# A change to a kernel

A Trainium2 kernel in raw Bass. Each change is traced through the code before it is run; then its result is given, and at the end why.

## The inputs

From the reference program:

~~~python
kernel_name = 'mk_gnn_resnorm_d4_gnn_r64_5759e9'
~~~

The reference program's inputs, by name, type and shape:

~~~text
x: float32 [100000, 32]
src: int32 [25000]
dst: int32 [25000]
edge_attr3_2x32: float32 [25000, 2, 32]
edge_attr_3: float32 [25000, 3]
edge_attr_32: float32 [25000, 32]
edge_weight: float32 [25000]
L0_gnn_w1: float32 [1, 64]
L0_gnn_b1: float32 [64]
L0_gnn_w2: float32 [64, 384]
L0_gnn_b2: float32 [384]
L2_gnn_W1: float32 [96, 64]
L2_gnn_b1: float32 [64]
L2_gnn_W2: float32 [64, 32]
L2_gnn_b2: float32 [32]
L3_gnn_W1: float32 [32, 32]
L3_gnn_b1: float32 [32]
L3_gnn_W2s: float32 [32, 64]
L3_gnn_b2s: float32 [64]
L3_gnn_W2d: float32 [32, 64]
L3_gnn_b2d: float32 [64]
L3_gnn_attn: float32 [1, 2, 32]
~~~

## The kernel

This version passes the check below. Parts that the changes do not touch are left out, as marked.

~~~python
from contextlib import ExitStack
from functools import partial
from math import pi, sqrt
import concourse.bass as bass
from concourse import mybir
N_NODES, FEAT = 100000, 32
N_EDGES = 25000
P = 128
T = -(-N_EDGES // P)
E_PAD = P * T
FULL = N_EDGES // T
EVEN = FULL // 16 * 16
# ... lines 13 to 19 left out
HEADS, HF = 2, 64
# ... lines 21 to 26 left out
ENDS = 8
# ... lines 28 to 34 left out
SLOTS_IN_WINDOW = 16
# ... lines 36 to 39 left out
GATHER_CHUNK = 28
# ... lines 41 to 73 left out
def gnn_kernel(nc, x, src, dst, r_feat, rel, turned_attr, edge_weight, w1, b1, w2, b2,
# ... lines 75 to 77 left out
    with ExitStack() as ctx:
# ... lines 79 to 100 left out
        A_tmp, tmp_wide = edge_rows(tmp_words, FEAT), edge_rows(tmp_words, FEAT + 1)
        work = sb("work", [P, T, HF])
        work_flat = work[:].rearrange("p t f -> p (t f)")
        tmp_flat = tmp_words[:, 0:T * FEAT]
        def flat(ap):
            return ap.rearrange("p a b -> p (a b)")
        def carver(of):
            at = [0]
            def carve(parts, *dims, dt=f32):
                n = 1
                for d in dims:
                    n *= d
                words = n if dt in (f32, i32) else n // 2
                view = of[0:parts, at[0]:at[0] + words]
                at[0] += words
                assert at[0] <= of.shape[1]
                if dt is not f32:
                    view = view.bitcast(dt)
                if len(dims) == 2:
                    view = view.rearrange("p (a b) -> p a b", b=dims[1])
                if len(dims) == 3:
                    view = view.rearrange("p (a b c) -> p a b c", b=dims[1], c=dims[2])
                return view
            return carve
        src_i = tmp_words[:, T * FEAT:T * (FEAT + 1)].bitcast(i32)
        dst_i = sb("dst_i", [P, T], i32)
        nxt_i = sb("nxt_i", [P, T], i32)
        pos_i = sb("pos_i", [P, T], i32)
        out_i = sb("out_i", [P, T], i32)
        ew = msg_words[:, T * FEAT:T * (FEAT + 1) + 4]
        dst_f = sb("dst_f", [P, T])
        is_last = sb("is_last", [P, T])
        not_last = sb("not_last", [P, T])
        same = sb("same", [P, T])
        same_pen = sb("same_pen", [P, T])
        in_first = sb("in_first", [P, T])
        in_first_pen = sb("in_first_pen", [P, T])
        in_final = sb("in_final", [P, T])
        joined_pen = sb("joined_pen", [P, ENDS])
        dinv = sb("dinv", [P, T])
        stat = sb("stat", [P, T])
        std = sb("std", [P, T])
        r3 = sb("r3", [P, T])
        small = sb("small", [P, 4, T])
        small2 = sb("small2", [P, 4, T])
        idx_short = nxt_i
        idx_next = sb("idx_next", [P, T], i32)
        out_short = sb("out_short", [P, T], i32)
        same_short, in_first_short, dinv_short = small[:, 1, :], small[:, 2, :], small[:, 3, :]
        n_short = sb("n_short", [1, 1], i32)
        n_short2 = sb("n_short2", [1, 1], i32)
        end_column, edges_in, ends_row = (r3[:, FEW * k:FEW * (k + 1)] for k in range(3))
        same2, in_first2, dinv2, idx2, out2 = dst_f, r3, dinv, idx_next, nxt_i
        row_base = sb("row_base", [P, 1])
        n_ends = sb("n_ends", [1, 1], i32)
        n_long, most_edges = sb("n_long", [1, 1], i32), sb("most_edges", [P, 1])
        ident = sb("ident", [P, P])
        ones = sb("ones", [P, 32])
        eps_t, one_eps, two_eps, three_eps = (sb(name, [P, 1]) for name in ("eps_t", "one_eps", "two_eps", "three_eps"))
        rows = sb("rows", [32, 8, P])
        diag = sb("diag", [P, P])
        slot_key, slot_ones = diag[:, 0:FEW], diag[:, FEW:2 * FEW]
        seam_state = sb("seam_state", [32, P])
        seam_shift = sb("seam_shift", [32, P])
        carry = sb("carry", [P, 32])
        carried = sb("carried", [P, ENDS, 32])
        end_col = sb("end_col", [P, 32])
        w2_rows = sb("w2fold", [P, PATHS])
        w2fold = w2_rows[0:HID0 + 1, :]
        w1col = sb("w1col", [HID0 + 1, 1])
        b1col = sb("b1col", [HID0 + 1, 1])
        gw2_rows = sb("gw2", [P, 2 * HF])
        gw2 = gw2_rows[0:HF + 1, :]
        gtmp = sb("gtmp", [HF + 1, HF])
        attn_rep = sb("attn_rep", [P, HF])
        gw1 = sb("gw1", [P, P])
        gw3_rows = sb("gw3", [P, FEAT])
        gw3 = gw3_rows[0:HF + 1, :]
        gb1 = sb("gb1", [P, FEAT])
        gb1c = sb("gb1c", [P, FEAT])
# ... lines 181 to 187 stand in the diff
        banks = [all_banks[:, b, :] for b in range(8)]
        def node_products(i, w):
            return banks[2 + i % NODE_DEEP * 2 + w]
        loaded_dst, loaded_src, loaded_edges = sem("loaded_dst"), sem("loaded_src"), sem("loaded_edges")
        loaded_w, pads_ready = sem("loaded_w"), sem("pads_ready")
        pool_seq, consts_ready, dve_seq = sem("pool_seq"), sem("consts_ready"), sem("dve_seq")
        src_rows = [sem(f"src_rows_{c}") for c in range(CHUNKS)]
        dst_rows = [sem(f"dst_rows_{c}") for c in range(CHUNKS)]
        pos_rows = sem("pos_rows")
        x_loaded, x_stored = [sem(f"x_loaded_{k}") for k in range(X_SLOTS)], [sem(f"x_stored_{k}") for k in range(XP_SLOTS)]
        node_pos_in, x_copied = sem("node_pos_in"), sem("x_copied")
        var_ready, std_ready = sem("var_ready"), sem("std_ready")
        centered, squared = sem("centered"), sem("squared")
        source_ready = sem("source_ready")
        ends_ready, ends_turned = sem("ends_ready"), sem("ends_turned")
        carry_ready, carry_turned = sem("carry_ready"), sem("carry_turned")
        onehots_ready, onehots_used = sem("onehots_ready"), sem("onehots_used")
        digits_ready, lo_seq, lo_ready = sem("digits_ready"), sem("lo_seq"), sem("lo_ready")
        count_copied, pos_f_ready = sem("count_copied"), sem("pos_f_ready")
        counted, summed = sem("counted"), sem("summed")
        pos_turned, pos_int, pos_stored = sem("pos_turned"), sem("pos_int"), sem("pos_stored")
        weights_folded, cw_done = sem("weights_folded"), sem("cw_done")
        ew_turned, ew_copied, ew_stored = sem("ew_turned"), sem("ew_copied"), sem("ew_stored")
        ew_in = [sem(f"ew_in_{k}") for k in range(EW_SLOTS)]
        hid_ready, radial_ready, radial_used = sem("hid_ready"), sem("radial_ready"), sem("radial_used")
        table_ready, table_stored = sem("table_ready"), sem("table_stored")
        gather_ok = sem("gather_ok")
        msg_cleared = sem("msg_cleared")
        zeros_stored, count_ready, count_turned = sem("zeros_stored"), sem("count_ready"), sem("count_turned")
        short_ready = sem("short_ready")
        few_done, more_done, rest_done = sem("few_done"), sem("more_done"), sem("rest_done")
        hop_done, hop_rest = sem("hop_done"), sem("hop_rest")
        first_hop_ready, first_hop_out = sem("first_hop_ready"), sem("first_hop_out")
        sums2_in = [sem(f"sums2_in_{c}") for c in range(CHUNKS)]
        short_in = sem("short_in")
        acc_ready = sem("acc_ready")
        sums_in = [sem(f"sums_in_{c}") for c in range(CHUNKS)]
        n_loaded = [sem(f"n_loaded_{s}") for s in range(SLOTS)]
        n_turned, n_xt, n_mm = sem("n_turned"), sem("n_xt"), sem("n_mm")
        n_bank, seam_taken = sem("n_bank"), sem("seam_taken")
        n_var, n_std, n_z, n_zsq, n_out = sem("n_var"), sem("n_std"), sem("n_z"), sem("n_zsq"), sem("n_out")
        n_stored = [sem(f"n_stored_{s}") for s in range(SLOTS)]
        cleared = sem("cleared")
        mlp_in, maxima_taken = sem("mlp_in"), sem("maxima_taken")
        e_cat, e_turned, e_catT = sem("e_cat"), sem("e_turned"), sem("e_catT")
        e_h, e_hT, e_v, e_vused = sem("e_h"), sem("e_hT"), sem("e_v"), sem("e_vused")
        a_cat, a_turned, a_catT, a_mm = sem("a_cat"), sem("a_turned"), sem("a_catT"), sem("a_mm")
        a_act, a_used = sem("a_act"), sem("a_used")
        window_rows = [[sem(f"window_rows_{k}_{s}") for s in range(SLOTS)] for k in (3, 4)]
        wide_rows, wide_in = sem("wide_rows"), sem("wide_in")
        rf_in = [sem(f"rf_in_{s}") for s in range(SLOTS)]
        exp_req, exp_done = sem("exp_req"), sem("exp_done")
        res_mm, res_used = sem("res_mm"), sem("res_used")
        w_ready, w_exp = sem("w_ready"), sem("w_exp")
        msg_ready, msg_turned, msg_T = sem("msg_ready"), sem("msg_turned"), sem("msg_T")
        msg_mm, msg_out = sem("msg_mm"), sem("msg_out")
        f_centered, f_squared, f_var, f_std = sem("f_centered"), sem("f_squared"), sem("f_var"), sem("f_std")
        prod_used, node_seq, a_weighed = sem("prod_used"), sem("node_seq"), sem("a_weighed")
        a_leaky = sem("a_leaky")
        final_ready, scattered = sem("final_ready"), sem("scattered")
        run_ready, first_sums = sem("run_ready"), sem("first_sums")
        cv = carver(msg_words[:, 0:T * FEAT])
        hi_hot = cv(P, HIST_SLOTS * 2, HI, dt=f16)
        rel_t = cv(P, T, 3)
        cv = carver(A_sum[:].rearrange("p t f -> p (t f)"))
        lo_hot = cv(P, HIST_SLOTS * 2, P, dt=f16)
        lo_far = cv(P, HIST_SLOTS, P, dt=f16)
        cv = carver(work_flat)
        iota16 = cv(P, HI, dt=f16)
        hid_rows = cv(P, PAIRS_DEEP, 2 * P)
        hidT = hid_rows[0:HID0 + 1]
        prod = cv(P, 4, 640)
        path_sums = cv(P, GATHER_CHUNK, 40)
        ff = cv(P, GATHER_CHUNK, 16)
        g5_words = cv(P, GATHER_CHUNK, 80)
        g5 = g5_words.rearrange("p t (i k v) -> p t i k v", i=5, k=2)
        vec_a = cv(P, GATHER_CHUNK, 24)
        ew_rows = flat(prod)[:, 0:2 * P].rearrange("p (b e) -> p b e", b=2)
        x_in = cv(P, X_SLOTS, D_ROWS, FEAT)
        cv = carver(A_sum[:].rearrange("p t f -> p (t f)"))
# ... lines 268 to 276 left out
        kept, run, before, run_end, spare = cv(P, T), cv(P, T), cv(P, T), cv(P, T), cv(P, TOP)
# ... lines 278 to 325 left out
        cat3 = cv(P, SLOTS, 4, HF + 1)
        cat3_rows = cv(P, SLOTS, 4 * P)
        catT3 = cat3_rows[0:HF + 1]
        rf = cv(P, SLOTS, 4, HF)
        leaky = cv(P, SLOTS, 4, HF)
        first_rows, msgT = cv(P, ENDS, HF), cv(P, GATHER_CHUNK * FEAT)
# ... lines 332 to 354 left out
        def pipeline(eng, *steps, after={}, loop=False, head=0):
            lag = len(steps) - 1
            def turn(i, parity):
                for k, step in enumerate(steps):
                    if step is None or isinstance(i, int) and not 0 <= i - k < QUADS:
# ... lines 360 to 443 left out
        def _(sp):
# ... lines 445 to 462 left out
            sp.dma_start(wide[:, 0:T * FEAT], flat(A_dst[:])).then_inc(zeros_stored, 16)
# ... lines 464 to 468 left out
            for to, of in (
                (w2raw[0:HID0, :], w2), (w2raw[HID0:HID0 + 1, :], b2.rearrange(row, a=1)),
                (w1col[0:HID0, :], w1[0, :].rearrange(col, b=1)), (b1col[0:HID0, :], b1.rearrange(col, b=1)),
                (gw2[0:32, 0:HF], g_w2s), (gw2[0:32, HF:2 * HF], g_w2s), (gw2[32:64, HF:2 * HF], g_w2d),
                (gw2[HF:HF + 1, 0:HF], g_b2s.rearrange(row, a=1)),
                (gw2[HF:HF + 1, HF:2 * HF], g_b2s.rearrange(row, a=1)),
                (gtmp[HF:HF + 1, :], g_b2d.rearrange(row, a=1)),
# ... lines 476 to 524 left out
            sp.wait_ge(table_ready, parts_until(1))
            with sp.If(n > FEW):
                sp.dma_start(tables[1].rearrange(main3, t=T), tmp_wide).then_inc(table_stored, 16)
            with sp.Else():
                sp.dma_start(tables[1].rearrange(main3, t=T)[:, 0:FEW, :], tmp_wide[:, 0:FEW, :]).then_inc(table_stored, 16)
            n2 = sp.value_load(n_short2[0:1, 0:1], min_val=0, max_val=T)
            node_chunks(sp, load_nodes, ahead[1], ahead[2], False)
            sp.wait_ge(table_ready, parts_until(2))
            with sp.If(n2 > FEWEST2):
                sp.dma_start(tables[2].rearrange(main3, t=T), A_msg).then_inc(table_stored, 16)
            with sp.Else():
                sp.dma_start(tables[2].rearrange(main3, t=T)[:, 0:FEW2, :], A_msg[:, FEW:FEW + FEW2, :]).then_inc(table_stored, 16)
            node_chunks(sp, load_nodes, ahead[2], ahead[3], True)
            sp.wait_ge(first_hop_out, 16 * FEWEST)
            sp.wait_ge(short_in, 4)
            sp.wait_ge(acc_ready, 1)
            for c in range(CHUNKS):
                sp.dma_start(chunk(A_msg, c), chunk(edge_sums.rearrange(main3, t=T), c)).then_inc(sums_in[c], 16)
            sp.wait_ge(hop_done, 16 * FEWEST2 * 3)
            sp.wait_ge(short_in, 5)
            for c in range(CHUNKS):
                sp.dma_start(chunk(A_tmp, c), chunk(edge_sums2.rearrange(main3, t=T), c)).then_inc(sums2_in[c], 16)
            exchange(3, A_dst)
            for slot in range(SLOTS):
                sp.wait_ge(n_stored[slot], 16 * (D_CHUNKS // 2 + 1))
            sp.dma_start(mlp_words, mlp_weights).then_inc(mlp_in, 16)
            sp.dma_start(turned_rows, turned_attr).then_inc(mlp_in, 16)
            exchange(4, A_dst, LAST_PIECES)
            edges = r_feat.rearrange("e h f -> e (h f)")
            def load_rf(q, slot, rest_row):
                sp.wait_ge(a_used, q + 1)
                for a, b in PIECES:
                    sp.dma_start(rf[a:b, slot], edges[a * T:b * T, :].rearrange("(p t) f -> p t f", t=T)
                                 [:, bass.ds(q * 4, 4), :]).then_inc(rf_in[slot], 16)
                sp.dma_start(rf[FULL:P, slot], edges[bass.ds(rest_row, 4), :].rearrange("(p t) f -> p t f", p=1)
                             ).then_inc(rf_in[slot], 16)
            true_quads = REST // 4
            assert REST % 4 == 0 and true_quads % 2 == 1 and QUADS % 2 == 1
            for i in range(true_quads // 2):
                for slot in range(SLOTS):
                    load_rf(i * 2 + slot, slot, i * 8 + (FULL * T + 4 * slot))
            load_rf(true_quads - 1, 0, N_EDGES - 4)
            load_rf(true_quads, 1, 0)
            for i in range((true_quads + 1) // 2, QUADS // 2):
                for slot in range(SLOTS):
                    load_rf(i * 2 + slot, slot, 0)
            load_rf(QUADS - 1, 0, 0)
            sp.wait_ge(scattered, 16 * T)
        @block.gpsimd
        def _(pool):
            pool.memset(src_i[:], SKIP)
            pool.memset(dst_i[:], PAD_DST)
            pool.memset(nxt_i[:], PAD_NEXT)
            pool.memset(ew[:], 0.0)
            pool.memset(rel_t, 1.0).then_inc(pads_ready, 1)
            pool.memset(w1col[:], 0.0)
            pool.memset(b1col[:], 1.0)
            pool.memset(gw2_rows[:], 0.0)
            pool.memset(gw1[:], 0.0)
            pool.memset(src_wide[:, REST:T, FEAT], float(SKIP))
            pool.memset(A_src[:, REST:T, :], 0.0).then_inc(pads_ready, 1)
            pool.memset(ones[:], 1.0)
            pool.memset(eps_t[:], EPS)
            pool.memset(one_eps[:], ONE_EPS)
            pool.memset(two_eps[:], TWO_EPS)
            pool.memset(three_eps[:], THREE_EPS)
            pool.memset(zero_hot[:], 0.0)
            pool.memset(all_ones, 1.0)
            pool.memset(upto, 1.0)
            pool.memset(ident[:], 0.0).then_inc(pool_seq, 1)
            pool.wait_ge(pool_seq, 1)
            pool.affine_select(out=ident[:], in_=ident[:], compare_op=ALU.not_equal, fill=1.0, base=0,
                               pattern=[[-1, P]], channel_multiplier=1)
            pool.affine_select(out=upto, in_=upto, compare_op=ALU.is_ge, fill=0.0, base=0,
                               pattern=[[1, P]], channel_multiplier=-1)
            pool.iota(left, pattern=[[-1, T]], base=T, channel_multiplier=0, allow_small_or_imprecise_dtypes=True)
            pool.iota(edge_no, pattern=[[1, T]], base=1, channel_multiplier=T)
            pool.iota(iota16, pattern=[[1, HI]], base=0, channel_multiplier=0,
                      allow_small_or_imprecise_dtypes=True).then_inc(consts_ready, 1)
            for padded in (w2_rows,):
# ... lines 605 to 617 stand in the diff
                        in_offset=bass.IndirectOffsetOnAxis(ap=idx[:, t:t + 1], axis=0),
                        bounds_check=limit, oob_is_err=False).then_inc(done(t), 16)
            pool.wait_ge(loaded_src, 48)
            pool.wait_ge(pads_ready, 2)
            issued = {"hist": 0, "radial": 0, "cleared": 0}
            def keep_to_histogram():
                issued["hist"] += 1
                k = issued["hist"]
                need = int(1.6 * k - 85) - SLACK_HOTS
                if k % 4 == 0 and need > 0:
                    pool.wait_ge(onehots_used, min(need, T // 2) + HIST_SLOTS)
            def keep_to_radial():
                issued["radial"] += 1
                k = issued["radial"]
# ... lines 632 to 640 stand in the diff
                   keep=keep_to_histogram)
            pool.wait_ge(loaded_dst, 96)
            pool.wait_ge(zeros_stored, 80)
            gather_dst(range(DST_FIRST * GATHER_CHUNK), keep_to_histogram)
            pool.wait_ge(pos_stored, 32)
            gather(lambda t: pos_x[:, t:t + 1], pos_table, src_i, node_limit, lambda t: pos_rows, range(plain),
                   keep=keep_to_radial)
            for k in range(XP_SLOTS):
                pool.wait_ge(x_stored[k], 16 * len(range(k, D_CHUNKS + 1, XP_SLOTS)))
# ... lines 650 to 656 stand in the diff
            def short_columns(move, done, columns, keep=None):
                for t in columns:
                    if keep and keep(t):
                        pool.wait_ge(n_out, keep(t))
                    move(t).then_inc(done, 16)
                if columns.stop < FEWEST:
                    return
                turns["short"] += 1
                with pool.If(n > FEWEST):
                    for t in range(FEWEST, FEW):
                        move(t).then_inc(more_done, 16)
                    pool.wait_ge(more_done, 16 * (FEW - FEWEST) * turns["short"])
                with pool.If(n > FEW):
                    pool.wait_ge(msg_cleared, 1)
                    for t in range(FEW, T):
                        move(t).then_inc(rest_done, 16)
                    pool.wait_ge(rest_done, 16 * (T - FEW) * turns["short"])
                pool.sem_inc(short_in, 1)
            def second_columns(move):
                turns["second"] += 1
                for t in range(FEWEST2):
                    move(t).then_inc(hop_done, 16)
                with pool.If(n2 > FEWEST2):
                    for t in range(FEWEST2, T):
                        move(t).then_inc(hop_rest, 16)
                    pool.wait_ge(hop_rest, 16 * (T - FEWEST2) * turns["second"])
                pool.sem_inc(short_in, 1)
            def take_short(column, of, idx):
                return lambda t: pool.indirect_dma_start(
                    out=column(t), out_offset=None, in_=of,
                    in_offset=bass.IndirectOffsetOnAxis(ap=idx[:, t:t + 1], axis=0),
                    bounds_check=edge_limit, oob_is_err=False)
            def put_short(of, idx, column):
                return lambda t: pool.indirect_dma_start(
                    out=of, out_offset=bass.IndirectOffsetOnAxis(ap=idx[:, t:t + 1], axis=0),
                    in_=column(t), in_offset=None, bounds_check=edge_limit, oob_is_err=False)
            pool.wait_ge(table_stored, 16 * parts_until(0))
            pool.wait_ge(gather_ok, 2)
            short_columns(take_short(lambda t: msg_wide[:, t, :], tables[0], idx_short), few_done, range(FEWEST),
                          keep=lambda t: max(t - 24, 0) // 15)
            first_out = put_short(edge_sums, out_short, lambda t: A_sum[:, t, :])
            pool.wait_ge(first_hop_ready, 1)
            short_columns(first_out, first_hop_out, range(FIRST_OUT[0]))
            pool.wait_ge(first_hop_ready, 2)
            short_columns(first_out, first_hop_out, range(FIRST_OUT[0], FIRST_OUT[1]))
            pool.wait_ge(table_stored, 16 * parts_until(1))
            pool.wait_ge(gather_ok, 3)
            n2 = pool.value_load(n_short2[0:1, 0:1], min_val=0, max_val=T)
            second_columns(take_short(lambda t: msg_wide[:, t, :], tables[1], idx2))
            short_columns(first_out, first_hop_out, range(FIRST_OUT[1], FIRST_OUT[2]))
            pool.wait_ge(table_stored, 16 * parts_until(2))
            pool.wait_ge(gather_ok, 4)
            second_columns(take_short(lambda t: A_msg[:, t, :], tables[2], idx2))
            short_columns(first_out, first_hop_out, range(FIRST_OUT[2], FEWEST))
            pool.wait_ge(acc_ready, 1)
            second_columns(put_short(edge_sums2, out2, lambda t: A_tmp[:, t, :]))
            for slot in range(SLOTS):
                pool.wait_ge(n_stored[slot], 16 * (D_CHUNKS // 2 + 1))
            for k, of, order in zip((3, 4), compact, WINDOW_ORDER):
                pool.wait_ge(table_stored, 16 * parts_until(k))
                pool.wait_ge(gather_ok, k + 2)
                with pool.If(n > FEW):
                    for c in range(CHUNKS):
                        gather(lambda t: of[:, t, :], tables[k], pos_i, edge_limit, lambda t: wide_rows,
                               range(c * GATHER_CHUNK + SLOTS_IN_WINDOW, (c + 1) * GATHER_CHUNK))
                    pool.wait_ge(wide_rows, 16 * CHUNKS * (GATHER_CHUNK - SLOTS_IN_WINDOW) * (k - 2))
                pool.sem_inc(wide_in, 1)
                for i, c in enumerate(order):
                    here = window_rows[k - 3][i % SLOTS]
# ... lines 726 to 732 stand in the diff
                    pool.indirect_dma_start(
                        out=out, out_offset=bass.IndirectOffsetOnAxis(ap=out_i[:, t:t + 1], axis=0),
                        in_=A_dst[:, t, :], in_offset=None, bounds_check=node_limit,
                        oob_is_err=False).then_inc(scattered, 16)
        @block.scalar
        def _(act):
            done = {"root": 0, "square": 0, "norm": 0}
            def next_root(scale, bias=None):
                done["root"] += 1
                act.wait_ge(var_ready, done["root"])
                nc.scalar.activation(std[:], stat[:], ACT.Sqrt, scale=scale,
                                     bias=bias[:] if bias else 0.0).then_inc(std_ready, 1)
            def norm_steps(of, squares=A_sum, order=range(CHUNKS), scale=1.0 / FEAT, bias=eps_t):
                base = done["norm"]
                done["norm"] += len(order)
                def square(i):
                    act.wait_ge(f_centered, base + i + 1)
                    nc.scalar.activation(chunk(squares, order[i]), chunk(of, order[i]), ACT.Square).then_inc(f_squared, 1)
                def take_root(i):
                    act.wait_ge(f_var, base + i + 1)
                    nc.scalar.activation(chunk(std, order[i]), chunk(stat, order[i]), ACT.Sqrt, scale=scale,
                                         bias=bias[:]).then_inc(f_std, 1)
                return square, take_root
            def norm(of, scale=1.0 / FEAT, bias=eps_t):
                in_turn(*norm_steps(of, scale=scale, bias=bias))
            def square_sources():
                act.wait_ge(centered, 1)
                nc.scalar.activation(source_squares, A_src[:], ACT.Square).then_inc(squared, 1)
            act.wait_ge(consts_ready, 1)
            act.wait_ge(digits_ready, 1)
            for i in range(T // GATHER_CHUNK):
                for k in range(HIST_UNITS):
                    slot = k % HIST_SLOTS
                    act.wait_ge(onehots_used, i * HIST_UNITS + (k + 1))
                    t = bass.ds(i * GATHER_CHUNK + (2 * k + 1), 1)
                    far = lo_far[:, slot, :]
                    nc.scalar.activation(far, iota16[:, 0:P], ACT.Abs, bias=minus_lo[:, t]).then_inc(lo_seq, 1)
                    act.wait_ge(lo_seq, i * HIST_UNITS + (k + 1))
                    nc.scalar.activation(lo_hot[:, 2 * slot + 1, :], far, ACT.Relu, scale=-1.0,
                                         bias=ones[:, 0:1]).then_inc(lo_ready, 1)
            def copy_x(c):
                parts, n_rows = (P, D_ROWS) if c < D_CHUNKS else (TAIL_P, TAIL_ROWS)
                to = x_out[0:parts, c % XP_SLOTS, 0:n_rows, :]
                act.wait_ge(x_loaded[c % X_SLOTS], 16 * (c // X_SLOTS + 1))
                if c == 0:
                    act.wait_ge(counted, 1)
                    act.wait_ge(node_pos_in, 32)
                if c >= XP_SLOTS:
                    act.wait_ge(x_stored[c % XP_SLOTS], 16 * (c // XP_SLOTS))
                nc.scalar.copy(to[:, :, FEAT], node_pos[0:parts, c * D_ROWS:c * D_ROWS + n_rows])
                nc.scalar.copy(to[:, :, 0:FEAT], x_in[0:parts, c % X_SLOTS, 0:n_rows, :]).then_inc(x_copied, 1)
            act.wait_ge(ew_turned, 1)
            nc.scalar.copy(ew_rows[:, 0, :], banks[0][:, 0:P])
            nc.scalar.copy(ew_rows[0:T - P, 1, :], banks[1][0:T - P, 0:P]).then_inc(ew_copied, 1)
            act.wait_ge(ew_copied, 1)
            act.dma_start(ew_turned_rows[0:P, :], ew_rows[:, 0, :]).then_inc(ew_stored, 16)
            act.dma_start(ew_turned_rows[P:T, :], ew_rows[0:T - P, 1, :]).then_inc(ew_stored, 16)
            def load_ew(q):
                act.dma_start(ew_all[:, q % EW_SLOTS, :], ew_turned_rows[4 * q:4 * q + 4, :].rearrange("t p -> (t p)")
                              .partition_broadcast(HID0 + 1)).then_inc(ew_in[q % EW_SLOTS], 16)
            act.wait_ge(ew_stored, 32)
            act.wait_ge(pos_f_ready, 1)
            for q in range(EW_SLOTS):
                load_ew(q)
            copies = list(range(D_CHUNKS + 1))
            for _ in range(COPIES_FIRST[0]):
                copy_x(copies.pop(0))
            next_root(1.0)
            next_root(1.0)
            for _ in range(COPIES_FIRST[1]):
                copy_x(copies.pop(0))
            act.wait_ge(loaded_w, 16 * N_WEIGHT_LOADS)
            act.sem_inc(hid_ready, PAIRS_DEEP)
            for u in range(T // 2):
                slot = u % SLOTS
                q = u // 2
                act.wait_ge(ew_in[q % EW_SLOTS], 16 * (q // EW_SLOTS + 1))
                act.wait_ge(radial_ready, u + 1)
                nc.scalar.activation(hidT[:, u % PAIRS_DEEP, :], ew_all[:, q % EW_SLOTS, slot * 2 * P:(slot + 1) * 2 * P], ACT.Relu,
                                     bias=b1col[:], scale=w1col[:]).then_inc(hid_ready, 1)
# ... lines 813 to 933 left out
            def copy_turned3(q, slot):
                act.wait_ge(a_turned, q + (1 + SLOTS))
                act.wait_ge(a_mm, q + 1)
                nc.scalar.copy(catT3[:, slot, :], banks[slot][0:HF + 1, :]).then_inc(a_catT, 1)
            def slope(q, slot):
                act.wait_ge(a_mm, q + (1 + SLOTS))
                act.wait_ge(a_used, q + 1)
                nc.scalar.activation(leaky[:, slot], banks[2 + slot][:].rearrange("p (t g) -> p t g", t=4)
                                     [:, :, HF:2 * HF], ACT.Copy, scale=NEG_SLOPE).then_inc(a_act, 1)
# ... lines 943 to 966 left out
            def take_product(columns, n):
                act.wait_ge(msg_mm, n)
                to = A_msg[:, columns, :].rearrange("p t f -> p (t f)")
# ... lines 970 to 1028 left out
        def _(pe):
# ... lines 1030 to 1079 left out
            for k in range(2):
                pe.wait_ge(weights_folded, k + 1)
                nc.tensor.matmul(banks[4 + k][:, 0:P], nodes_t[:], nodes_w[:, 0:P], start=True, stop=True).then_inc(cw_done, 1)
# ... lines 1083 to 1103 left out
            def nodes(window, chunks):
# ... lines 1105 to 1116 left out
                def products(i, c, j, s, nr):
# ... lines 1118 to 1120 left out
                    for k in range(nr // 4):
                        for w in range(2):
                            last = nc.tensor.matmul(node_products(i, w)[0:parts, k * P:(k + 1) * P],
                                                    n_xT[:, s, k * parts:(k + 1) * parts],
                                                    nodes_w[:, w * P:(w + 1) * P], start=True, stop=True)
# ... lines 1126 to 1172 left out
            def turn_cat3(q, slot):
                pe.wait_ge(a_cat, q + 1)
                pe.wait_ge(a_catT, q + 1)
                for j in range(4):
                    last = turn(banks[slot][0:HF + 1, j * P:(j + 1) * P], cat3[:, slot, j, :], P)
# ... lines 1178 to 1224 left out
        def _(v):
# ... lines 1226 to 1236 left out
            def ts(o, a, s1, op0, s2=None, op1=None):
                if op1 is None:
# ... lines 1239 to 1273 left out
            def seam(to, width, state_row, carry_row, mask, op0, op1, first, back=False, columns=None):
# ... lines 1275 to 1296 left out
                def add_carry_few(at):
                    by_mask = carried[:, :, w]
                    step(tt(by_mask, bcast(mask[:, at], width), mid(carry[:, w], ENDS), op0))
                    step(tt(to[:, at, :], to[:, at, :], by_mask, op1))
                if columns:
                    return (add_carry_few if columns.stop - columns.start == ENDS else add_carry)(columns)
                columns = to.shape[1]
                before_it = dict(count)
                with v.If(ends_reg[0] > ENDS):
                    add_carry(slice(0, columns))
                    v.sem_inc(dve_seq, 1)
                count.update(before_it)
                with v.Else():
                    add_carry_few(slice(columns - ENDS, columns) if back else slice(0, ENDS))
# ... lines 1311 to 1431 left out
            step(tt(gw2[HF:HF + 1, HF:2 * HF], gw2[HF:HF + 1, HF:2 * HF], gtmp[HF:HF + 1, :], ALU.add))
# ... lines 1433 to 1435 left out
            v.tensor_copy(gw3[HF:HF + 1, :], gb1[HF:HF + 1, :])
# ... lines 1437 to 1441 left out
            step(tt(nodes_w[:, 0:P], ident[:], nodes_t[:], ALU.subtract))
# ... lines 1443 to 1446 left out
            step(v.tensor_copy(nodes_w[:, P:2 * P], banks[5][:, 0:P]))
            for w, n in ((gw1, P), (gw3, HF + 1)):
                step(total(end_col[0:n, 0:1], w[0:n, :]))
                step(ts(end_col[0:n, 0:1], end_col[0:n, 0:1], -1.0 / FEAT, ALU.mult))
                if w is gw3:
# ... lines 1452 to 1464 left out
            def make_short():
# ... lines 1466 to 1477 left out
                step(ts(carry[:, 0:1], carry[:, 0:1], float(SLOTS_IN_WINDOW), ALU.is_gt, float(T), ALU.mult))
# ... lines 1479 to 1874 left out
            def move_window(layer, c, k):
                rows, base = compact[layer], c * GATHER_CHUNK
                if k == 0:
                    i = WINDOW_ORDER[layer].index(c)
                    v.wait_ge(wide_in, layer + 1)
                    v.wait_ge(window_rows[layer][i % SLOTS], 16 * SLOTS_IN_WINDOW * (i // SLOTS + 1))
# ... lines 1881 to 1909 left out
            def join_ends():
                last = slice(T - ENDS, T)
                step(tt(carried[:], bcast(joined_pen[:], FEAT), mid(A_sum[:, T - ENDS - 1, :], ENDS), ALU.add))
                step(tt(A_sum[:, last, :], A_sum[:, last, :], carried[:], ALU.max))
# ... lines 1914 to 1927 left out
            with v.If(ends_reg[0] > ENDS):
# ... lines 1929 to 1941 left out
                seam(*maxima_seam, columns=slice(0, T))
# ... lines 1943 to 1945 left out
            with v.Else():
                after = {SEAM_TURN: [lambda: seam(*maxima_seam, columns=slice(0, ENDS))]}
# ... lines 1948 to 1976 left out
            v.memset(cat3_rows[HF:P], 0.0)
            step(v.memset(cat3[:, :, :, HF:HF + 1], 1.0))
# ... lines 1979 to 1984 left out
            def score(q, slot):
# ... lines 1986 to 1988 left out
                tt(en_rf, banks[2 + slot][:].rearrange("p (t g) -> p t g", t=4)[:, :, 0:HF], rf[:, slot], ALU.mult)
                done(tt(leaky[:, slot], banks[2 + slot][:].rearrange("p (t g) -> p t g", t=4)[:, :, HF:2 * HF],
# ... lines 1991 to 2013 left out
            def normalise(rows, columns, sums_to, n):
# ... lines 2015 to 2018 left out
                tt(A_msg[:, columns, :], rows[:, :, 0:FEAT], rows[:, :, FEAT:HF], ALU.add).then_inc(msg_ready, 1)
            def add_up(columns, n):
                v.wait_ge(msg_out, n)
                for f in range(FEAT):
                    so_far = A_sum[:, columns.start - 1, f:f + 1] if columns.start else 0.0
                    last = v.tensor_tensor_scan(out=A_sum[:, columns, f], data0=same[:, columns], data1=A_msg[:, columns, f],
# ... lines 2025 to 2056 left out
            def ends_spread(of, first_last):
# ... lines 2058 to 2061 left out
                seam(both, HEADS, 4, 5, in_final[:, T - 2 * ENDS - n:T], ALU.mult, ALU.add, 0.0, back=True,
                     columns=slice(ENDS + n, 2 * ENDS + n))
                return both
            def last_weights():
# ... lines 2066 to 2068 left out
                seam(pair_b, HEADS, 2, 3, in_first_pen, ALU.add, ALU.max, -BIG, columns=slice(0, ENDS))
# ... lines 2070 to 2076 left out
                seam(pair_d, HEADS, 0, 1, in_first, ALU.mult, ALU.add, 0.0, columns=slice(0, ENDS))
# ... lines 2078 to 2092 left out
            with v.If(long_reg > ENDS):
# ... lines 2094 to 2099 left out
                seam(pair_b, HEADS, 2, 3, in_first_pen, ALU.add, ALU.max, -BIG, columns=slice(0, T))
                def spread_all(to, of, tmp):
                    step(tt(tmp[:], of[:], bcast(is_last[:], HEADS), ALU.mult))
                    step(scan(to, tmp, not_last, ALU.mult, ALU.add, 0.0, back=True))
                    seam(to, HEADS, 4, 5, in_final, ALU.mult, ALU.add, 0.0, back=True, columns=slice(0, T))
# ... lines 2105 to 2108 left out
                seam(pair_b, HEADS, 0, 1, in_first, ALU.mult, ALU.add, 0.0, columns=slice(0, T))
# ... lines 2110 to 2126 left out
                seam(*message_seam, columns=slice(0, T))
                in_turn(center, variance, scale, parts=len(LAST_ORDER))
            count.update(before_it)
            with v.Else():
# ... lines 2131 to 2149 left out
                seam(*message_seam, columns=slice(0, ENDS))
# ... lines 2151 to 2189 left out
~~~

## The check

Each version is built for the chip and then run in the instruction-level simulator with its race detector on. The run must end, and the outputs must be finite and agree with the reference within bounds. A version can fail by a data race, a semaphore race, a deadlock, NaN or inf, wrong values, a read of memory that it has not written, or a refusal by the build. The simulator fills memory that was never written with NaN and refuses most reads of bytes that still belong to an earlier tile.

## Change 1, to the kernel above

~~~diff
--- before.py
+++ after.py
@@ -181,7 +181,6 @@
         nodes_w = sb("nodes_w", [P, 2 * P])
         nodes_t = sb("nodes_t", [P, P])
         zero_hot = sb("zero_hot", [P, P], f16)
-        dead_words = gtmp[0:1]
         near_masks = sb("near_masks", [P, 4 * P], mybir.dt.uint8)
         far_masks = nodes_t[:].bitcast(mybir.dt.uint8)
         all_banks = ctx.enter_context(nc.psum_tensor("bank", [P, 8, 512], f32))
@@ -605,13 +604,13 @@
                 pool.memset(padded[:], 0.0)
             pool.memset(hid_rows, 0.0).then_inc(pads_ready, 1)
             node_limit, edge_limit = pool.to_reg(N_NODES - 1), pool.to_reg(E_PAD - 1)
-            def gather(column, of, idx, limit, done, columns=range(T), keep=None, spaced=False):
+            def gather(column, of, idx, limit, done, columns=range(T), keep=None, cleared_tile=None):
                 for t in columns:
                     if keep:
                         keep()
-                    if spaced:
+                    if cleared_tile is not None:
                         issued["cleared"] += 1
-                        pool.memset(dead_words, 0.0).then_inc(cleared, 1)
+                        pool.memset(cleared_tile, 0.0).then_inc(cleared, 1)
                         pool.wait_ge(cleared, issued["cleared"])
                     pool.indirect_dma_start(
                         out=column(t), out_offset=None, in_=of,
@@ -632,9 +631,9 @@
                 need = min(int(0.37 * k) - SLACK_PAIRS, PAIRS_CAP)
                 if k % 4 == 0 and need > 0:
                     pool.wait_ge(prod_used, need + SLOTS)
-            def gather_dst(columns, keep, spaced=False):
+            def gather_dst(columns, keep, cleared_tile=None):
                 gather(lambda t: A_dst[:, t, :], x, dst_i, node_limit, lambda t: dst_rows[t // GATHER_CHUNK], columns,
-                       keep=keep, spaced=spaced)
+                       keep=keep, cleared_tile=cleared_tile)
             plain = PLAIN * GATHER_CHUNK
             assert plain <= REST
             gather(lambda t: A_src[:, t, :], x, src_i, node_limit, lambda t: src_rows[t // GATHER_CHUNK], range(plain),
@@ -650,7 +649,7 @@
             gather(lambda t: src_wide[:, t, :], x_pos, src_i, node_limit, lambda t: src_rows[t // GATHER_CHUNK],
                    range(plain, T), keep=keep_to_radial)
             gather_dst(range(DST_FIRST * GATHER_CHUNK, 4 * GATHER_CHUNK), keep_to_radial)
-            gather_dst(range(4 * GATHER_CHUNK, T), keep_to_radial, True)
+            gather_dst(range(4 * GATHER_CHUNK, T), keep_to_radial, gtmp[0:HF])
             pool.wait_ge(short_ready, 1)
             n = pool.value_load(n_short[0:1, 0:1], min_val=0, max_val=T)
             turns = {"short": 0, "second": 0}
@@ -726,7 +725,7 @@
                     if i >= SLOTS:
                         pool.wait_ge(here, 16 * SLOTS_IN_WINDOW * (i // SLOTS))
                     gather(lambda t: of[:, t, :], tables[k], pos_i, edge_limit, lambda t: here,
-                           range(c * GATHER_CHUNK, c * GATHER_CHUNK + SLOTS_IN_WINDOW), spaced=True)
+                           range(c * GATHER_CHUNK, c * GATHER_CHUNK + SLOTS_IN_WINDOW), cleared_tile=nodes_w[:])
             for i, c in enumerate(LAST_ORDER):
                 pool.wait_ge(final_ready, i + 1)
                 for t in range(T)[c] if isinstance(c, slice) else range(c * GATHER_CHUNK, (c + 1) * GATHER_CHUNK):
~~~

### Trace

1. The diff in order.
- Hunk 1 removes `dead_words = gtmp[0:1]`, a [1, 64] view.
- Hunk 2 changes the parameter `spaced` of `gather` to `cleared_tile`. The Pool memset before each gather now writes that tile, and still increments `cleared` by 1 and waits on `issued["cleared"]`.
- Hunk 3 passes the parameter through `gather_dst`.
- Hunk 4 passes `gtmp[0:HF]` for columns 112 to 195 of the `dst_i` gather.
- Hunk 5 passes `nodes_w[:]`, [128, 256] fp32, for the window gathers of `tables[3]` and `tables[4]`.

2. Names and calls. `dead_words` had one printed use, in the memset, and that line now names `cleared_tile`. The calls without the argument get `None`, so `if cleared_tile is not None` skips them, as `spaced=False` did. `gather_dst(..., keep_to_radial, gtmp[0:HF])` places the tile in the third parameter, which is `cleared_tile`. The two wide gathers under `pool.If(n > FEW)` pass no tile, so `issued["cleared"]` still advances only outside the conditional. That matters because a Python counter advanced in a skipped block would make a later wait too high.

3. Operand legality. Both tiles are fp32 SBUF tensors written by Pool. `gtmp[0:HF]` covers partitions 0 to 63 and 64 words each. `nodes_w[:]` covers 128 partitions and 256 words. Neither view is PSUM, and neither leaves its tensor (`gtmp` is [65, 64]). No allocation changes, so no space sum is needed.

4. The semaphore `cleared`. T is ceil(25000/128) = 196. The first spaced call does 196 - 112 = 84 memsets: trip 1 increments to 1 and waits for 1, trip 42 reaches 42, trip 84 reaches 84. Window gathers continue at 85. Each order entry adds `SLOTS_IN_WINDOW` = 16, and with 7 chunks per layer (196/28), if each appears once, that is 112 per layer, ending at 84 + 224 = 308. Only this memset increments `cleared` in the printed lines, and Pool waits for each value before the next memset. A later increment cannot meet an earlier wait.

5. Could consecutive memsets of the same tile collide across the Q7 cores? Each core writes its own 16 partitions, and the wait on the completion increment stands between any two of them. The write after write is ordered.

6. Is anything live in `gtmp[0:64]`? The printed accesses are the load `gtmp[HF:HF + 1, :]` from `g_b2d` and the DVE add `tt(gw2[HF:HF + 1, HF:2 * HF], ..., gtmp[HF:HF + 1, :], ALU.add)`. Both are on partition 64. The memset stops at partition 63. `[0:HF]` excludes exactly the `g_b2d` row. There is no shared byte and no read of the cleared rows.

7. Now `nodes_w`, which holds real values. DVE writes it: `tt(nodes_w[:, 0:P], ident[:], nodes_t[:], ALU.subtract)` and `tensor_copy(nodes_w[:, P:2 * P], banks[5][:, 0:P])`. PE reads it as the moving operand: once per k in the `cw_done` fold, and in `products`, as `nodes_w[:, w * P:(w + 1) * P]` for w = 0 and 1. If a memset landed before the last product, node outputs would be zeroed or raced.

8. Where is the first memset of it? Pool program order before the window loop is: the second hop, `acc_ready`, then `for slot in range(SLOTS): pool.wait_ge(n_stored[slot], 16 * (D_CHUNKS // 2 + 1))`. The layer loop follows, with waits on `table_stored` and `gather_ok`. So both slots must have stored D_CHUNKS // 2 + 1 chunks first.

9. Is that all the chunks? The copy code uses `range(D_CHUNKS + 1)`, so there are D_CHUNKS + 1 chunks including the tail. With `SLOTS` = 2 (`slot * 2 * P` of a four-column quad) and one store per chunk, equal counts on both slots require D_CHUNKS odd, and (D_CHUNKS + 1)/2 = D_CHUNKS // 2 + 1 is then the whole share of each slot. An even D_CHUNKS would leave slot 1 one store short and the wait could never be met. The node store lines are left out, so one store per chunk rests on this count. SP uses the same threshold before reloading with `mlp_weights`, after its `node_chunks(..., ahead[2], ahead[3], True)` has issued the last loads.

10. Does a completed store imply that PE has finished reading? The node chain names `n_mm`, `n_var`, `n_std`, `n_z`, `n_out`, `n_stored`; the store sends out values computed from the products. The Trainium skill (the TensorE page) states that matmuls start and complete in program order, so an increment on the last matmul of a chunk covers both w halves and the earlier chunks. The DMA count of 16 is the full one and each slot has its own semaphore. The chain therefore orders the last product read before the memset. The DVE writes precede the PE reads and are covered through them.

11. Is `nodes_w` read after the node phase? The printed lines of the edge stages name `catT3`, `leaky`, `rf` and `msgT`, and weights at `gw1`, `gw2`, `gw3` and the MLP buffers. The printed alias beside it is `far_masks = nodes_t[:]...`, on `nodes_t`, which is a separate allocation. No printed line takes `nodes_w` for `mlp_words` or `turned_rows`; their definitions are left out.

12. Does the longer memset upset pacing? It is 256 words per partition rather than 64. The gathers are consumed through `dst_rows` and `window_rows` counts, which are unchanged, and slot reuse is held by `wait_ge(here, 16 * SLOTS_IN_WINDOW * (i // SLOTS))`. Nothing printed relies on elapsed time. A slower Pool only delays the waiters, and the new memset needs no semaphore of theirs, so no cycle forms.

13. Weighing. Every semaphore value is the same as before. The `gtmp` write misses the one live row. The riskiest new access is the clear of `nodes_w`, live through the node phase, and it is closed by `pool.wait_ge(n_stored[slot], 16 * (D_CHUNKS // 2 + 1))` for both slots. What remains is a hidden reader in a left-out line. The forecast is that the version passes.

Verdict before the run: it passes the check (chance of passing: 92 in 100).

### Result

The version passed the check. It also gave the right result on a Trainium2 chip.

## Why change 1 passed

A near version failed with a data race:

~~~text
RaceCondition: Single-core race (core 0)
WRITE(carried) without proper synchronization with prior op WRITE(carried) which is Pool instruction #477, but this WRITE is only synchronized with Pool instructions through #32.
Prior Instruction I-1115 :  PL Memset out=[dt.float32@carried_set:[[256, 128], [1, 256]]] mode=Const constant=0  update:S[cleared]++1
Current Instruction I-12327 : DVE TensorTensor out=[dt.float32@carried_set:[[256, 128], [1, 256]]] in=[dt.float32@in_first_set:[[196, 128], [1, 8], [0, 32]], dt.float32@carry_set:[[32, 128], [0, 8], [1, 32]]] op=AluOpType.mult  update:S[dve_seq]++1
~~~

From that version to this one:

~~~diff
--- before.py
+++ after.py
@@ -650,5 +650,5 @@
                    range(plain, T), keep=keep_to_radial)
             gather_dst(range(DST_FIRST * GATHER_CHUNK, 4 * GATHER_CHUNK), keep_to_radial)
-            gather_dst(range(4 * GATHER_CHUNK, T), keep_to_radial, flat(carried))
+            gather_dst(range(4 * GATHER_CHUNK, T), keep_to_radial, gtmp[0:HF])
             pool.wait_ge(short_ready, 1)
             n = pool.value_load(n_short[0:1, 0:1], min_val=0, max_val=T)
~~~

The place that could most easily break is the tile that Pool clears before each `dst_i` gather from column 112 on. `gather_dst(range(4 * GATHER_CHUNK, T), keep_to_radial, gtmp[0:HF])` keeps it right. The printed accesses to `gtmp` are the `g_b2d` load and the DVE add, both at `gtmp[HF:HF + 1, :]`, partition 64; the memset ends at partition 63.

The near version passed `flat(carried)` there. `carried` is DVE's scratch: `add_carry_few` writes `by_mask = carried[:, :, w]` through `tt(by_mask, bcast(mask[:, at], width), ...)`. The message pairs the Pool memset that increments `cleared` (I-1115) with a DVE multiply into `carried` (I-12327), whose ordering reaches Pool only through #32, while the memset is #477. The printed increments and waits on `cleared` are Pool's own, so by itself it gives DVE no order. The rule, from the message: two engines' writes to the same bytes need a synchronised order, even if the zeros are never read.

The window gathers clear `nodes_w[:]`, which PE does read. Pool first waits for `n_stored[slot]` in both slots; that those stores follow the last product rests on lines left out.

The trace in hindsight. The forecast was right. Step 6 decided the hunk in which the near version failed: the live row of `gtmp` is partition 64 and the clear stops at 63. Recounted: 196 - 112 = 84 memsets, then 7 × 16 × 2 = 224, ending at 308. Steps 9 and 10 rest partly on left-out lines: one store per chunk, the odd `D_CHUNKS`, and the link from `n_mm` through to `n_stored`. Step 11 could not see where `mlp_words` and `turned_rows` lie. The pass, under the race detector, settles for this run that no unordered access to `nodes_w` was reported and that the `n_stored` waits are met; the chip run gave right values as well.

To carry over. When a spacing or dummy write is moved onto a named buffer, list every other engine's access to those exact partitions and find the wait that orders each, before and after the write. A semaphore that only the writing engine waits on orders nobody else by itself.
